# A change to a kernel

A Trainium2 kernel in raw Bass. Each change is traced through the code before it is run; then its result is given, and at the end why.

## The inputs

From the reference program:

~~~python
kernel_name = 'mk_flamingo_gated_d1_seqx_r4_5d6da5'
~~~

The reference program's inputs, by name, type and shape:

~~~text
x: float32 [4, 1024, 256]
ctx_1024: float32 [4, 154, 256]
g_xattn: float32 [1]
g_ffn: float32 [1]
L0_xattn_Wk: float32 [256, 256]
L0_xattn_Wv: float32 [256, 256]
L0_xattn_Wq: float32 [256, 256]
L0_xattn_Wo: float32 [256, 256]
L0_xattn_p_params: float32 [16, 9]
L0_ffn_gate_w: float32 [8, 256]
L0_ffn_correction_bias: float32 [8]
L0_ffn_Wg: float32 [8, 256, 128]
L0_ffn_Wu: float32 [8, 256, 128]
L0_ffn_Wd: float32 [8, 128, 256]
L0_ffn_Wg_s: float32 [256, 128]
L0_ffn_Wu_s: float32 [256, 128]
L0_ffn_Wd_s: float32 [128, 256]
~~~

## The kernel

This version passes the check below. Parts that the changes do not touch are left out, as marked.

~~~python
from contextlib import ExitStack
import concourse.bass as bass
import numpy as np
from concourse import mybir
F32 = mybir.dt.float32
F32R = mybir.dt.float32r
ALU = mybir.AluOpType
ACT = mybir.ActivationFunctionType
AX_X = mybir.AxisListType.X
P = 128
B, S, D = 4, 1024, 256
KL = 154
K1 = KL - P
KPAD = 160
H, HD = 16, 16
DIST = 4
E, I = 8, 128
NT = S // P
C = D // P
HALF = 512
NSTK = H // 2
PAIR = 2 * KL
SW = PAIR + 2 * DIST
NG = H // 4
SCALE = HD ** -0.5
EPS = 1e-5
NEG = -1e30
NE1 = E + 1
ROUTE_SCALE = 2.5
CONST = {}
# ... lines 31 to 36 left out
NKEPT = CONST["ident"][0]
NCONST = _at
# ... lines 39 to 41 left out
    def put(name, value):
        lo, hi = CONST[name]
        c[:, lo:hi] = value
# ... lines 45 to 64 left out
def attention(nc, outer, ctx, x1, tg, t):
    def sb(name, shape, dt=F32, where=ctx):
        return where.enter_context(nc.sbuf_tensor(name, shape, dt))
    def sem(name):
        return outer.enter_context(nc.semaphore(name))
    TU = NT // 2
    gates = sb("gates", [P, 2], where=outer)
    wo = sb("wo", [P, 2, D], where=outer)
# ... lines 73 to 75 left out
    raw = sb("raw", [P, NG, HALF], where=outer)
# ... lines 77 to 79 left out
    wk, wv = sb("wk", [P, C, NSTK, 96]), sb("wv", [P, C, D])
# ... lines 81 to 83 left out
    cst = sb("cst", [P, NKEPT])
    def con(name, p0=0, p1=P):
        lo, hi = CONST[name]
        return cst[p0:p1, lo:hi]
    rel = sb("rel", [P, 2 * DIST + 1])
# ... lines 89 to 104 left out
    tp = sb("tp", [P, H, 32])
    mx, nm = sb("mx", [P, NT, H]), sb("nm", [P, NT, 2 * H])
    mt = sb("mt", [2 * H, HALF], F32R)
    wq = raw[:, 0, :].rearrange("p (c d) -> p c d", c=C)
    den_d = nc.dram_tensor("den_d", (4, NG * HALF), F32).ap()
    rden_d = nc.dram_tensor("rden_d", (4, NG * HALF), F32).ap()
    W = [ctx.enter_context(nc.psum_tensor(f"work{i}", [P, HALF], F32)) for i in range(2)]
    SM = ctx.enter_context(nc.psum_tensor("smax", [P, 2, HALF], F32))
    STP = ctx.enter_context(nc.psum_tensor("sT", [P, 2, HALF], F32))
    ST = [STP[:, i, :] for i in range(2)]
    M_START = (SM, STP)
    OT = [ctx.enter_context(nc.psum_tensor(f"oT{i}", [P, HALF], F32)) for i in range(2)]
    x_in, w_in, c_in = [sem(f"x_in{i}") for i in range(B)], sem("w_in"), sem("ctx_in")
    const_set, pool_set, wq_set, rel_set = sem("const_set"), sem("pool_set"), sem("wq_set"), sem("rel_set")
    rel_step = sem("rel_step")
    waited = sem("waited")
    g_set = sem("g_set")
    stat_s, mv_s, veps_s, rstd_s, xn_s = sem("stat"), sem("mv"), sem("veps"), sem("rstd"), sem("xn")
    xT_ps, xT_hi, work_free = sem("xT_ps"), sem("xT_hi"), sem("work_free")
    k_ps, kp_s, kh_s, kl_s, v_ps = sem("k_ps"), sem("kp"), sem("k_hi"), sem("k_lo"), sem("v_ps")
    q_ps, q_hi = sem("q_ps"), sem("q_hi")
    ks_in, k2_s, v_s = [sem(f"ks_in{g}") for g in range(NG)], sem("k2"), sem("v")
    qs_in, ms_in = [[sem(f"qs_in{h}{part}") for part in range(2)] for h in range(2)], sem("ms_in")
    sm_ps, sx_s, mx_s = sem("scores_ps"), sem("sx"), sem("mx")
    relc_s, d_s, sadd_s, sub_s = sem("relc"), sem("d"), sem("sadd"), sem("sub")
    nmh_s, nm_s, mT_ps, mT_s = sem("nm_hi"), sem("nm"), sem("mT_ps"), sem("mT")
    st_ps, exp_s, pv_ps, raw_s = sem("sT_ps"), sem("exp"), sem("pv_ps"), sem("raw")
    shift_in, den_out, den_in, rden_s, rden_out, rden_in = sem("shift_in"), sem("den_out"), sem("den_in"), sem("rden"), sem("rden_out"), sem("rden_in")
    at_s, y_ps = sem("at"), sem("y_ps")
    NI = 20
    NW0, NWORK = 13, 18
    X_USE, V_USE, Q_USE, K_USE, M_USE, Y_USE = (0, 11), 2, (3, 13), 5, (8, 15), (9, 16)
    K_PARTS = (range(0, 3), range(3, 6), range(6, 8))
    K_STEP, K_READ = (12, 13, 13, 14, 15, 16, 17, 17), (14, 17, 18)
    M0, NM = 3, TU * NSTK // 2
    def m_tile(h, p):
        return (0, 2, 1, 3)[p // NG] if h == 0 else TU + p // NG
    def m_stacks(p):
        s = 2 * (0, 2, 1, 3)[p % NG]
        return slice(s, s + 2)
    def body(unit, b, first=False, last=False):
        unit(b, 0, not first, not last)
        unit(b, 1, True, not last)
    def batches(eng, unit):
        body(unit, 0, first=True)
        with eng.Fori(0, B - 2) as k:
            body(unit, k + 1)
        body(unit, B - 1, last=True)
    def scores_done(eng):
        eng.wait_ge(st_ps, NI * 2 * B)
    def exp_done(eng):
        eng.wait_ge(exp_s, NI * 2 * B)
    def raw_done(eng):
        eng.wait_ge(raw_s, NG * 2 * B)
    def residual_done(eng):
        eng.wait_ge(work_free, NW0 + NWORK * B + Y_USE[0] + 2)
    def sync(sp, load_weights):
        sp.dma_start(x1[:, 0:NT, :], t["x"][0]).then_inc(x_in[0], 16)
        for dst, src in ((cst[:], t["cst"][:, 0:NKEPT]), (raw[:, 1, 0:2 * P], t["cst"][:, NKEPT:NKEPT + 2 * P]),
                         (rel[:], t["rel"]), (gates[:], t["gates"]),
                         (raw[:, 0, :], t["wq"].rearrange("p c d -> p (c d)")), (wk[:], t["wk"]), (wv[:], t["wv"]),
                         (wo[:], t["wo"])):
            sp.dma_start(dst, src).then_inc(w_in, 16)
        sp.dma_start(ctxb[:], t["ctx"][0]).then_inc(c_in, 16)
        sp.wait_ge(w_in, 8 * 16)
        for i in range(1, B):
            sp.dma_start(x1[:, i * NT:(i + 1) * NT, :], t["x"][i]).then_inc(x_in[i], 16)
        def q_stack(h, part):
            n = slice(h * HALF, (h + 1) * HALF)
            for r, src in enumerate((qh, ql, qh)):
                for i in (2 * part, 2 * part + 1):
                    sp.dma_start(qs[32 * r:32 * r + 32, i::4, n].bitcast(F32),
                                 src[32 * i:32 * i + 32, :, :].bitcast(F32)).then_inc(qs_in[h][part], 16)
        def k_stack(g):
            sp.dma_start(ks[0:96, 2 * g:2 * g + 2, :].bitcast(F32), km[:, 2 * g:2 * g + 2, 0:PAIR].bitcast(F32))\
                .then_inc(ks_in[g], 16)
        def m_stack(b, h):
            q0 = HALF // 2 if h == 0 else 0
            sp.wait_ge(mT_s, 2 * b + h + 1)
            sp.dma_start(qs[96:128, :, h * HALF + q0:(h + 1) * HALF].bitcast(F32),
                         mt[:, q0:HALF].unsqueeze(1).broadcast_to([32, NSTK, HALF - q0]).bitcast(F32)).then_inc(ms_in, 16)
        def divisors(u):
            sp.wait_ge(raw_s, NG * (u + 1))
            sp.dma_start(den_d.rearrange("j (g n) -> j g n", g=NG), raw[HD::32, :, :]).then_inc(den_out, 16)
            sp.wait_ge(den_out, 16 * (u + 1))
            sp.dma_start(dent[:], den_d.rearrange("j (p n) -> (j p) n", p=32)).then_inc(den_in, 16)
            for j in range(4):
                sp.dma_start(raw[32 * j + HD:32 * j + 32, 0:2, :], raw[32 * j:32 * j + HD, 2:4, :]).then_inc(shift_in, 16)
            sp.wait_ge(rden_s, u + 1)
            sp.dma_start(rden_d.rearrange("j (p n) -> (j p) n", p=32), dent[:]).then_inc(rden_out, 16)
            sp.wait_ge(rden_out, 16 * (u + 1))
            for j in range(4):
                for k in range(2):
                    sp.dma_start(at[32 * j + HD * k:32 * j + HD * (k + 1), :, :].rearrange("p g n -> p (g n)"),
                                 rden_d[j:j + 1, 2 * k * HALF:2 * (k + 1) * HALF].broadcast_to([HD, 2 * HALF]))\
                        .then_inc(rden_in, 16)
        def unit(b, h, carry, ahead):
            u = 2 * b + h
            if h == 0 and ahead:
# ... lines 204 to 222 left out
            if h == 0 and not ahead:
                for part in range(2):
                    sp.wait_ge(qs_in[1][part], 16 * 6 * B)
                load_weights()
            if h == 0:
# ... lines 228 to 233 left out
        for part in range(2):
# ... lines 235 to 237 left out
            k_stack(g)
        sp.wait_ge(work_free, 12)
        for part in range(2):
            q_stack(1, part)
        m_stack(0, 0)
        batches(sp, unit)
        divisors(2 * B - 1)
    def gpsimd(pool):
        nc.gpsimd.memset(va[:], 0.0).then_inc(pool_set, 1)
        nc.gpsimd.memset(vb[:], 0.0).then_inc(pool_set, 1)
        nc.gpsimd.memset(tp[:], 0.0).then_inc(pool_set, 1)
        nc.gpsimd.memset(k2[:].bitcast(F32), 0.0).then_inc(pool_set, 1)
        pool.wait_ge(w_in, 8 * 16)
        def rstd_of(u):
            pool.wait_ge(mv_s, TU * (u + 1))
            nc.gpsimd.tensor_tensor(veps[:], mv[:, :, 1], con("eps"), ALU.add).then_inc(veps_s, 1)
            pool.wait_ge(veps_s, u + 1)
            nc.gpsimd.tensor_tensor(rstd[:], veps[:], con("mhalf"), ALU.pow).then_inc(rstd_s, 1)
        def short_chunk(b):
            pool.wait_ge(kl_s, 2 * (b + 1))
            pool.nop().then_inc(waited, 1)
            for par in range(2):
                src = km[:, par::2, 0:PAIR].rearrange("p s (j k) -> p s j k", j=2)[:, :, :, P:KL]
                dst = k2[0:96, par::2, :].rearrange("p s (q k) -> p s q k", q=4)[:, :, 2 * par:2 * par + 2, 0:K1]
                nc.gpsimd.tensor_copy(dst, src).then_inc(k2_s, 1)
        def values(use):
            pool.wait_ge(work_free, use + 1)
            pool.nop().then_inc(waited, 1)
            nc.gpsimd.tensor_copy(va[:, :, 0:HD], vs[:, 0:D].rearrange("p (h d) -> p h d", h=H)).then_inc(v_s, 1)
            strip = con("strip").unsqueeze(1).unsqueeze(3).broadcast_to([P, NG, 4, HD])
            nc.gpsimd.tensor_tensor(vb[:, :, :, 0:HD], strip,
                                    vs[:, D:D + 64].rearrange("p (g d) -> p g d", g=NG).unsqueeze(2)
                                    .broadcast_to([P, NG, 4, HD]), ALU.mult).then_inc(v_s, 1)
        def near(b, start):
            for i, (dt, band, width) in enumerate(((d0, "band0", P), (d1, "band1", 32))):
                n = 6 * b + 3 * i
                pool.wait_ge(sx_s, 8 * b + 4 * (i + 1))
                if i == 0 and not start:
                    pool.wait_ge(sadd_s, 4 * b)
                if not (i == 0 and start):
                    pool.wait_ge(d_s, 3 * b + i)
                pool.nop().then_inc(waited, 1)
                src = sx[:, i, :, PAIR:SW].rearrange("p s (j d) -> p s j d", j=2)
                nc.gpsimd.tensor_copy(relc[:].rearrange("p (s j) d -> p s j d", j=2), src).then_inc(relc_s, 1)
                pool.wait_ge(relc_s, 2 * b + i + 1)
                rot = con("rot").rearrange("p (r d) -> p r d", r=4).unsqueeze(1).broadcast_to([P, H, 4, DIST])
                nc.gpsimd.tensor_tensor(rotc[:], relc[:].unsqueeze(2).broadcast_to([P, H, 4, DIST]), rot,
                                        ALU.mult).then_inc(rel_step, 1)
                pool.wait_ge(rel_step, n + 1)
                nc.gpsimd.tensor_tensor(rotc[:, :, :, 0:2], rotc[:, :, :, 0:2], rotc[:, :, :, 2:4],
                                        ALU.add).then_inc(rel_step, 1)
                pool.wait_ge(rel_step, n + 2)
                nc.gpsimd.tensor_tensor(relr[:], rotc[:, :, :, 0], rotc[:, :, :, 1], ALU.add).then_inc(rel_step, 1)
                pool.wait_ge(rel_step, n + 3)
                nc.gpsimd.tensor_tensor(
                    dt[:].rearrange("p h (a r) -> p h a r", r=4),
                    relr[:].unsqueeze(2).broadcast_to([P, H, width // 4, 4]),
                    con(band).rearrange("p (a r) -> p a r", r=4).unsqueeze(1).broadcast_to([P, H, width // 4, 4]),
                    ALU.mult).then_inc(d_s, 1)
            pool.wait_ge(d_s, 3 * b + 2)
            nc.gpsimd.tensor_tensor(d1[:], d1[:], con("causal1").unsqueeze(1).broadcast_to([P, H, 32]),
                                    ALU.add).then_inc(d_s, 1)
        def unit(b, h, carry, ahead):
            u = 2 * b + h
            if ahead:
                rstd_of(u + 2)
            if carry and h == 0:
                pool.wait_ge(pv_ps, NG * u)
                values(NW0 + NWORK * (b - 1) + V_USE)
            if h == 1 and ahead:
                near(b + 1, False)
                pool.wait_ge(st_ps, NI * (u + 1))
                short_chunk(b + 1)
        rstd_of(0)
        rstd_of(1)
        short_chunk(0)
        values(7)
        near(0, True)
        batches(pool, unit)
    def scalar(act):
        act.wait_ge(w_in, 8 * 16)
        nc.scalar.activation(tg[:], gates[:], ACT.Tanh).then_inc(g_set, 1)
        nc.scalar.copy(idr[:], raw[:, 1, 0:P]).then_inc(const_set, 1)
        nc.scalar.mul(wqh[:], wq, SCALE).then_inc(wq_set, 1)
        def constants_late():
            nc.scalar.copy(cmask[:], raw[:, 1, P:2 * P]).then_inc(const_set, 1)
            act.wait_ge(rel_set, 3)
            for r, src in enumerate((relh, relh, rell)):
                nc.scalar.copy(km[32 * r:32 * r + 32, :, PAIR:SW],
                               src[0:32, :, :].rearrange("p j d -> p (j d)").unsqueeze(1)
                               .broadcast_to([32, NSTK, 2 * DIST])).then_inc(const_set, 1)
        def selectors():
            act.wait_ge(pool_set, 4)
            for par in range(2):
                nc.scalar.copy(k2[96:128, par::2, :].rearrange("p s (q k) -> p s q k", q=4)[:, :, 2 * par:2 * par + 2, 0:K1],
                               con("head", 96, 128).rearrange("p (s j) -> p s j", j=2)[:, par::2, :].unsqueeze(3)
                               .broadcast_to([32, NG, 2, K1])).then_inc(const_set, 1)
            nc.scalar.copy(ks[96:128, :, :].rearrange("p s (j k) -> p s j k", j=2),
                           con("head", 96, 128).rearrange("p (s j) -> p s j", j=2).unsqueeze(3)
                           .broadcast_to([32, NSTK, 2, KL])).then_inc(const_set, 1)
        def x_hi(u, use):
            for c in range(C):
                act.wait_ge(xT_ps, 2 * u + c + 1)
                nc.scalar.copy(xth[:, c, :], W[(use + c) % 2][:]).then_inc(xT_hi, 1)
        def k_hi(b, start):
            act.wait_ge(kp_s, 3 * (b + 1))
            if not start:
                act.wait_ge(sm_ps, 2 * NM * b)
                act.wait_ge(k2_s, 2 * b)
                for g in range(NG):
                    act.wait_ge(ks_in[g], 16 * b)
            for j in range(2):
                nc.scalar.mul(km[:, :, j * KL:(j + 1) * KL], kp, con("odd", 0, 96)[:, j:j + 1]).then_inc(kh_s, 1)
        def q_out(u, use, chunks=range(C)):
            for c in chunks:
                act.wait_ge(q_ps, 2 * u + c + 1)
                nc.scalar.copy(qh[:, c, :], W[(use + c) % 2][:]).then_inc(q_hi, 1)
        def near(b, p, bank=SM):
            act.wait_ge(sm_ps, 2 * NM * b + p + 1)
            nc.scalar.copy(sx[:, m_tile(0, p), m_stacks(p), :], bank[:, :, 0:SW]).then_inc(sx_s, 1)
        def raw_out(u, g, start=False):
            act.wait_ge(pv_ps, NG * u + g + 1)
            if not start:
                act.wait_ge(at_s, 2 * (u - 1) + g % 2 + 1)
            nc.scalar.copy(raw[:, g, :], OT[g % 2][:]).then_inc(raw_s, 1)
        def unit(b, h, carry, ahead):
            u = 2 * b + h
            for i in range(NI):
# ... lines 366 to 375 left out
                if i == 11 and ahead:
                    for part in range(2):
                        act.wait_ge(qs_in[1 - h][part], 16 * 6 * (b + h + 1))
                if i in (11, 13) and ahead:
                    q_out(u + 2, NW0 + Q_USE[h], ((i - 11) // 2,))
# ... lines 381 to 383 left out
                    if i >= M0 and i - M0 < NM and m_tile(0, i - M0) < 2:
                        near(b + 1, i - M0)
                if i in (14, 17, 19):
                    raw_out(u, (14, 17, 19).index(i), start=not carry)
                if ahead and h == 0 and i == 19:
                    k_hi(b + 1, False)
        x_hi(0, 0)
        q_out(0, 2)
        constants_late()
        k_hi(0, True)
        x_hi(1, 8)
        selectors()
        for part in range(2):
            act.wait_ge(qs_in[0][part], 16 * 6)
        q_out(1, 10)
        for p in range(NM):
            if m_tile(0, p) < 2:
                near(0, p, M_START[p % 2])
        batches(act, unit)
        raw_out(2 * B - 1, 3)
    def vector(dve):
        dve.wait_ge(pool_set, 4)
        nc.vector.memset(va[:, :, HD:HD + 1], 1.0)
        for j in range(4):
            last_one = nc.vector.memset(vb[32 * j:32 * j + K1, :, j, HD:HD + 1], 1.0)
        last_one.then_inc(pool_set, 1)
        def norm_stats(b, h):
            u = 2 * b + h
            for i in range(TU):
                nc.vector.bn_stats(stats[:, i, :], x1[:, b * NT + TU * h + i, :]).then_inc(stat_s, 1)
            dve.wait_ge(stat_s, TU * (u + 1))
            dve.nop().then_inc(waited, 1)
            for i in range(TU):
                nc.vector.bn_aggr(mv[:, i, :], stats[:, i, :]).then_inc(mv_s, 1)
        def normalised(b, h, tiles=range(TU), start=False):
            u = 2 * b + h
            dve.wait_ge(rstd_s, u + 1)
            if not start:
                dve.wait_ge(xT_ps, 2 * u)
            for i in tiles:
                nc.vector.tensor_scalar(xn[:, i, :], x1[:, b * NT + TU * h + i, :], mv[:, i, 0:1], rstd[:, i:i + 1],
                                        ALU.subtract, ALU.mult).then_inc(xn_s, 1)
        def x_lo(u, use):
            for c in range(C):
                dve.wait_ge(xT_hi, 2 * u + c + 1)
                nc.vector.tensor_tensor(xtl[:, c, :], W[(use + c) % 2][:], xth[:, c, :], ALU.subtract)\
                    .then_inc(work_free, 1)
        def q_lo(u, use, chunks=range(C)):
            for c in chunks:
                dve.wait_ge(q_hi, 2 * u + c + 1)
                nc.vector.tensor_tensor(ql[:, c, :], W[(use + c) % 2][:], qh[:, c, :], ALU.subtract)\
                    .then_inc(work_free, 1)
        def k_in(b, use, part):
            stk = K_PARTS[part]
            dve.wait_ge(k_ps, 3 * b + part + 1)
            nc.vector.tensor_scalar(kp[:, stk.start:stk.stop, :],
                                    W[use % 2][0:96, 0:len(stk) * KL].rearrange("p (s k) -> p s k", s=len(stk)),
                                    rel[0:96, 2 * DIST:], None, ALU.add).then_inc(kp_s, 1)
            dve.wait_ge(kp_s, 3 * b + part + 1)
            nc.vector.nop().then_inc(work_free, 1)
        def v_in(b, use, start):
            dve.wait_ge(v_ps, b + 1)
            if not start:
                dve.wait_ge(v_s, 2 * b)
            nc.vector.tensor_copy(vs[:], W[use % 2][:, 0:D + 64]).then_inc(work_free, 1)
        def k_lo(b):
            for j in range(2):
                lo = km[64:96, :, j * KL:(j + 1) * KL]
                dve.wait_ge(kh_s, 2 * b + j + 1)
                nc.vector.scalar_tensor_tensor(lo, kp[64:96, :, :], con("odd", 64, 96)[:, j:j + 1], lo,
                                               ALU.mult, ALU.subtract).then_inc(kl_s, 1)
        def maximum(b, h, p, bank=SM):
            dve.wait_ge(sm_ps, NM * (2 * b + h) + p + 1)
            stk = m_stacks(p)
            nc.vector.reduce_max(mx[:, m_tile(h, p), 2 * stk.start:2 * stk.stop].rearrange("p (s j) -> p s j", s=2),
                                 bank[:, :, 0:PAIR].rearrange("p s (j k) -> p s j k", j=2), AX_X).then_inc(mx_s, 1)
        def by_stack(ap):
            return ap.rearrange("p (s j) k -> p s j k", j=2)
        def over(ap, n):
            return ap.rearrange("p (s j) -> p s j", j=2).unsqueeze(3).broadcast_to([P, NSTK, 2, n])
        def tile0(b, part):
            keys = sx[:, 0, :, 0:PAIR].rearrange("p s (j k) -> p s j k", j=2)[:, :, :, 0:P]
            if part == 0:
                dve.wait_ge(d_s, 3 * b + 1)
                nc.vector.tensor_tensor(keys, keys, by_stack(d0[:]), ALU.add).then_inc(sadd_s, 1)
            elif part == 1:
                dve.wait_ge(sadd_s, 4 * b + 1)
                nc.vector.reduce_max(mx[:, 0, :], keys, AX_X).then_inc(sadd_s, 1)
            else:
                dve.wait_ge(sadd_s, 4 * b + 2)
                nc.vector.tensor_tensor(keys, keys, over(mx[:, 0, :], P), ALU.subtract).then_inc(sub_s, 1)
# ... lines 475 to 489 left out
        def minus_max(b, h, start=False):
            r = slice(2 if h == 0 else TU, TU * (h + 1))
            dve.wait_ge(mx_s, 24 * b + (8 if h == 0 else 24))
            if not start:
                dve.wait_ge(mT_ps, 2 * b + h)
            nc.vector.tensor_scalar(nm[:, r, 0:H].bitcast(F32R), mx[:, r, :], -1.0, None, ALU.mult).then_inc(nmh_s, 1)
            dve.wait_ge(nmh_s, 2 * b + h + 1)
            nc.vector.scalar_tensor_tensor(nm[:, r, H:2 * H], mx[:, r, :], -1.0, nm[:, r, 0:H],
                                           ALU.mult, ALU.subtract).then_inc(nm_s, 1)
        def max_out(b, h, use, start=False):
            u = 2 * b + h
            q0 = HALF // 2 if h == 0 else 0
            dve.wait_ge(mT_ps, u + 1)
            if not start:
                dve.wait_ge(ms_in, 16 * u)
            nc.vector.tensor_copy(mt[:, q0:HALF], W[use % 2][0:32, q0:HALF]).then_inc(mT_s, 1)
            dve.wait_ge(mT_s, u + 1)
            nc.vector.nop().then_inc(work_free, 1)
        def reciprocals(u):
            dve.wait_ge(den_in, 16 * (u + 1))
            nc.vector.reciprocal(dent[:], dent[:]).then_inc(rden_s, 1)
        def divide(u, groups=range(2)):
            dve.wait_ge(rden_in, 128 * (u + 1))
            dve.wait_ge(shift_in, 64 * (u + 1))
            for g in groups:
                nc.vector.tensor_tensor(at[:, g, :], raw[:, g, :], at[:, g, :], ALU.mult).then_inc(at_s, 1)
        def residual(b, h, pr, use):
            dve.wait_ge(y_ps, 2 * (2 * b + h) + pr + 1)
            tile = b * NT + TU * h + 2 * pr
            xs = x1[:, bass.ds(tile, 2), :]
            nc.vector.scalar_tensor_tensor(xs, W[use % 2][:].rearrange("p (t d) -> p t d", t=2), tg[:, 0:1], xs,
                                           ALU.mult, ALU.add).then_inc(work_free, 1)
        def unused(n, b, use):
            dve.wait_ge(work_free, NW0 + NWORK * b + use)
            dve.sem_inc(work_free, n)
        def unit(b, h, carry, ahead):
# ... lines 526 to 528 left out
            for i in range(NI):
# ... lines 530 to 533 left out
                    norm_stats(b + 1, h)
                if i in (3, 4) and ahead:
                    normalised(b + 1, h, (2 * (i - 3), 2 * (i - 3) + 1))
                if i == 6 and ahead:
                    x_lo(u + 2, NW0 + X_USE[h])
                if i in K_READ and ahead and h == 0:
                    part = K_READ.index(i)
                    k_in(b + 1, NW0 + K_USE + part, part)
                if i == 10 and ahead and h == 0:
                    v_in(b + 1, NW0 + V_USE, False)
                if i == 9 and carry:
                    reciprocals(u - 1)
                if i in (13, 14) and carry:
                    divide(u - 1, (i - 13,))
                if diagonal and i in (10, 11, 12):
                    tile0(b + 1, i - 10)
                if i in (11, 13) and ahead:
                    q_lo(u + 2, NW0 + Q_USE[h], ((i - 11) // 2,))
                if i == 12 and not ahead:
                    unused(M_USE[h] - X_USE[h], b, X_USE[h])
                if i == 18:
                    if h == 0 or ahead:
                        minus_max(mb, mh)
                        if diagonal:
                            tile1(b + 1, 0)
                        max_out(mb, mh, NW0 + M_USE[h])
                    else:
                        unused(1, b, M_USE[h])
                if i == 19:
                    if diagonal:
                        tile1(b + 1, 1)
                        tile1(b + 1, 2)
                    if h == 0 and ahead:
                        k_lo(b + 1)
                    if carry:
                        for pr in range(2):
                            residual(b - 1 + h, 1 - h, pr, NW0 + Y_USE[h] + pr)
                    else:
                        unused(2, b, Y_USE[h])
        dve.wait_ge(x_in[0], 16)
        norm_stats(0, 0)
        dve.wait_ge(w_in, 8 * 16)
        dve.wait_ge(wq_set, 1)
        nc.vector.scalar_tensor_tensor(wql[:], wq, SCALE, wqh[:], ALU.mult, ALU.subtract).then_inc(wq_set, 1)
        nc.vector.tensor_scalar(reld[:], rel[:, DIST:2 * DIST], rel[:, 2 * DIST:], None, ALU.subtract)\
            .then_inc(rel_set, 1)
        dve.wait_ge(rel_set, 1)
        for j in range(2):
            nc.vector.tensor_scalar(relm[:, j, :], reld[:], con("odd")[:, j:j + 1], None, ALU.mult)
            last_one = nc.vector.tensor_scalar(relh[:, j, :], reld[:], con("odd")[:, j:j + 1], None, ALU.mult)
        last_one.then_inc(rel_set, 1)
        dve.wait_ge(rel_set, 2)
        nc.vector.tensor_tensor(rell[:], relm[:], relh[:], ALU.subtract).then_inc(rel_set, 1)
        normalised(0, 0, start=True)
        x_lo(0, 0)
        norm_stats(0, 1)
        q_lo(0, 2)
        normalised(0, 1)
        for part in range(3):
            k_in(0, 4 + part, part)
        v_in(0, 7, True)
        k_lo(0)
        x_lo(1, 8)
        q_lo(1, 10)
        for p in range(NM):
            if m_tile(0, p) >= 2:
                maximum(0, 0, p, M_START[p % 2])
            if p == 8:
                for part in range(3):
                    tile0(0, part)
        minus_max(0, 0, start=True)
        max_out(0, 0, 12, start=True)
        for part in range(3):
            tile1(0, part)
        for i in range(1, B):
            dve.wait_ge(x_in[i], 16)
        dve.wait_ge(g_set, 1)
        batches(dve, unit)
        def last_residual():
            unused(Y_USE[0], B, 0)
            for pr in range(2):
                residual(B - 1, 1, pr, NW0 + Y_USE[0] + pr)
        return lambda: reciprocals(2 * B - 1), lambda: divide(2 * B - 1), last_residual
    def tensor(pe):
        pe.wait_ge(w_in, 8 * 16)
        pe.wait_ge(wq_set, 2)
        ident = idr[:].bitcast(F32)
        pe.wait_ge(const_set, 1)
        def work(b, use):
            pe.wait_ge(work_free, NW0 + NWORK * b + use - 1)
            return W[(NW0 + use) % 2]
        START = NWORK - NW0
        def transposes(u, b, use, chunks=range(C)):
            for c in chunks:
                if not (isinstance(u, int) and u == 0):
                    pe.wait_ge(work_free, NW0 + NWORK * b + use + c - 1)
                w = W[(NW0 + use + c) % 2]
                pe.wait_ge(xn_s, TU * (u + 1))
                for j in range(TU):
                    last_one = nc.tensor.transpose(w[:, j * P:(j + 1) * P], xn[:, j, c * P:(c + 1) * P], ident)
                last_one.then_inc(xT_ps, 1)
        def keys(b, use_b, use, stacks=range(NSTK)):
            for s in stacks:
                part, k = s // 3, s % 3
                if k == 0:
                    pe.wait_ge(c_in, 16 * (b + 1))
                    pe.wait_ge(work_free, NW0 + NWORK * use_b + use + part - 1)
                for c in range(C):
                    last_one = nc.tensor.matmul(W[(NW0 + use + part) % 2][0:96, k * KL:(k + 1) * KL], wk[:, c, s, :],
                                                ctxb[:, c, 0:KL], start=(c == 0), stop=(c == C - 1))
                if s + 1 == K_PARTS[part].stop:
                    last_one.then_inc(k_ps, 1)
        def values_in(b, use_b, use, parts=range(5)):
            for part in parts:
                if part == 0:
                    pe.wait_ge(c_in, 16 * (b + 1))
                    pe.wait_ge(work_free, NW0 + NWORK * use_b + use - 1)
                w = W[(NW0 + use) % 2]
                j = part - 1
                for c in range(C):
                    if part == 0:
                        nc.tensor.matmul(w[:, 0:D], ctxb[:, c, 0:P], wv[:, c, :], start=(c == 0), stop=(c == C - 1))
                    else:
                        last_one = nc.tensor.matmul(w[32 * j:32 * j + 32, D:D + 64], ctxb[:, c, P:KPAD],
                                                    wv[:, c, :].rearrange("p (g j d) -> p g j d", g=NG, j=4)[:, :, j, :],
                                                    start=(c == 0), stop=(c == C - 1))
                if part == 4:
                    last_one.then_inc(v_ps, 1)
        def queries(use_b, x_use, use, pieces=range(4)):
            for m, c in (divmod(piece, C) for piece in pieces):
                if c == 0:
                    pe.wait_ge(work_free, NW0 + NWORK * use_b + x_use + 2)
                    pe.wait_ge(work_free, NW0 + NWORK * use_b + use + m - 1)
                w = W[(NW0 + use + m) % 2]
                for k, (wa, xa) in enumerate(((wql, xth), (wqh, xtl), (wqh, xth))):
                    last_one = nc.tensor.matmul(w[:], wa[:, c, m * P:(m + 1) * P], xa[:, c, :],
                                                start=(c == 0 and k == 0), stop=(c == C - 1 and k == 2))
                if c == C - 1:
                    last_one.then_inc(q_ps, 1)
        def max_scores(b, h, p):
            tile = m_tile(h, p)
            if p in (0, 2):
                pe.wait_ge(qs_in[h][p // 2], 16 * 6 * (b + 1))
            if h == 0 and p == 0:
                pe.wait_ge(kl_s, 2 * (b + 1))
# ... lines 679 to 691 left out
        def pair_scores(tile, p, bank):
            width = SW if tile < 2 else PAIR
            stk = m_stacks(p)
            for k, s in enumerate(range(stk.start, stk.stop)):
                last_one = nc.tensor.matmul(bank[:, k, 0:width], qs[0:96, s, tile * P:(tile + 1) * P], km[:, s, 0:width],
                                            start=True, stop=True)
                if tile == 0:
                    last_one = nc.tensor.matmul(bank[:, k, 0:PAIR].rearrange("p (j k) -> p j k", j=2)[:, :, 0:P], idr[:],
                                                cmask[:].unsqueeze(1).broadcast_to([P, 2, P]), start=False, stop=True,
                                                skip_group_check=True)
            last_one.then_inc(sm_ps, 1)
        def max_T(b, h, use_b, use):
            w = work(use_b, use)
            pe.wait_ge(nm_s, 2 * b + h + 1)
            for j in range(2 - 2 * h, TU):
                last_one = nc.tensor.transpose(w[0:32, j * P:(j + 1) * P], nm[:, TU * h + j, :], ident)
            last_one.then_inc(mT_ps, 1)
# ... lines 709 to 756 left out
        def project(b, h, pr, use_b, use):
            pe.wait_ge(at_s, 2 * (2 * b + h + 1))
            w = work(use_b, use)
            for k in range(2):
                j = 2 * pr + k
                for g in range(2):
                    last_one = nc.tensor.matmul(w[:, k * D:(k + 1) * D], at[:, g, j * P:(j + 1) * P], wo[:, g, :],
                                                start=(g == 0), stop=(g == 1))
            last_one.then_inc(y_ps, 1)
        def unit(b, h, carry, ahead):
            u = 2 * b + h
            start = h == 0 and not carry
            for i in range(NI):
# ... lines 770 to 780 left out
                if i in (9, 10, 11, 12) and ahead:
                    queries(b, X_USE[h], Q_USE[h], (i - 9,))
                if ahead and h == 0:
                    keys(b + 1, b, K_USE, [s for s in range(NSTK) if K_STEP[s] == i])
                if i == 19:
                    if h == 0 or ahead:
                        max_T(b + h, 1 - h, b, M_USE[h])
                    if carry:
                        for pr in range(2):
                            project(b - 1 + h, 1 - h, pr, b, Y_USE[h] + pr)
        transposes(0, -1, START)
        queries(-1, START, START + 2)
        keys(0, -1, START + 4)
        values_in(0, -1, START + 7)
        transposes(1, -1, START + 8)
        queries(-1, START + 8, START + 10)
        pe.wait_ge(pool_set, 5)
        pe.wait_ge(const_set, 5)
        for p in range(NM):
            if p in (0, 2):
                pe.wait_ge(qs_in[0][p // 2], 16 * 6)
            if p == 0:
                pe.wait_ge(kl_s, 2)
            if 2 <= p < 6:
                pe.wait_ge(sx_s, p - 1)
            elif 6 <= p < 10:
                pe.wait_ge(mx_s, p - 5)
            elif 10 <= p < 14:
                pe.wait_ge(sx_s, p - 5)
            elif p >= 14:
                pe.wait_ge(mx_s, p - 9)
            pair_scores(m_tile(0, p), p, M_START[p % 2])
# ... lines 813 to 817 left out
        def finish():
            for pr in range(2):
                project(B - 1, 1, pr, B, Y_USE[0] + pr)
        return finish
    return sync, gpsimd, scalar, vector, tensor, scores_done, exp_done, raw_done, residual_done
def experts(nc, ctx, x1, tg, t, out, attend):
    (attend_sync, attend_gpsimd, attend_scalar, attend_vector, attend_tensor, scores_done, exp_done, raw_done,
     residual_done) = attend
    def sb(name, shape, dt=F32):
        return ctx.enter_context(nc.sbuf_tensor(name, shape, dt))
    def sem(name):
        return ctx.enter_context(nc.semaphore(name))
    TB = HALF // P
    NBLK = B * S // HALF
    NR = 2 * E + 1
    XW = 2 * C * I + D
    wx = sb("wx", [P, NE1, XW])
    cst = sb("cst2", [P, NCONST])
    def con(name, p0=0, p1=P):
        lo, hi = CONST[name]
        return cst[p0:p1, lo:hi]
# ... lines 839 to 861 left out
    R = 3
    sg = sb("sg", [P, R, HALF])
    hh, hl = sb("hh", [P, R, HALF], F32R), sb("hl", [P, R, HALF], F32R)
    def bank(name):
        return ctx.enter_context(nc.psum_tensor(name, [P, HALF], F32))
    PY = [bank("py0"), bank("py1")]
    PG = [bank("pg0"), bank("pg1")]
    PM, PC = bank("pm"), bank("pc")
    PU = [bank("pu0"), bank("pu1")]
    w_in, c_in = [sem(f"wx_in{e}") for e in range(NE1)], sem("const_in")
# ... lines 872 to 876 left out
    sg_s, gu_ps, gu_free, cb_ps, h_done = sem("silu_set"), sem("gate_up_ps"), sem("gate_up_free"), sem("cw_ps"), sem("hidden_done")
    waited = sem("waited_b")
    hh_s, hl_done, hid_free = sem("hidden_hi"), sem("hidden_lo_done"), sem("hidden_free")
    fin_s, out_s, y_ps = sem("fin"), sem("out_stored"), sem("y_ps_b")
    block = ctx.enter_context(nc.Block())
    RG = 2
    PER = 2 * NE1
    NROUTE = 20
    LAST = NBLK // 2 - 1
    def turns(eng, item):
        item(0, 0, False)
        item(0, 1, False)
        with eng.Fori(0, LAST) as k:
            for i in range(2, PER + 2):
                item(k, i, False)
        for i in range(2, PER):
            item(LAST, i, True)
    def place(k, i, last):
        return 2 * k + i // NE1, i % NE1, not (last and i >= NE1)
    @block.sync
    def _(sp):
        def load_weights():
            for dst, src in ((cst[:], t["cst"]), (bias[:], t["bias"]), (gw[:], t["gw"])):
                sp.dma_start(dst, src).then_inc(c_in, 16)
            for e in range(NE1):
                sp.dma_start(wx[:, e, :], t["wx"][:, e, :]).then_inc(w_in[e], 16)
        attend_sync(sp, load_weights)
        with sp.Fori(0, NBLK) as n:
            sp.wait_ge(fin_s, 2 * (n + 1))
            sp.nop().then_inc(waited, 1)
            sp.dma_start(out[n], x1[:, bass.ds(n * TB, TB), :]).then_inc(out_s, 16)
        sp.wait_ge(out_s, 16 * NBLK)
    @block.gpsimd
    def _(pool):
        attend_gpsimd(pool)
        scores_done(pool)
        nc.gpsimd.memset(gst[:].bitcast(F32), 0.0).then_inc(gst_s, 1)
        nc.gpsimd.memset(cwc[:], 1.0).then_inc(gst_s, 1)
        pool.sem_inc(hl_done, R)
        pool.wait_ge(c_in, 3 * 16)
        def rstd_of(n):
            pool.wait_ge(mv_s, TB * (n + 1))
            nc.gpsimd.tensor_tensor(veps[:], mv[:, :, 1], con("eps"), ALU.add).then_inc(veps_s, 1)
            pool.wait_ge(veps_s, n + 1)
            nc.gpsimd.tensor_tensor(rstd[:], veps[:], con("mhalf"), ALU.pow).then_inc(rstd_s, 1)
        def hidden_lo(k, i):
            m = PER * k + i
            pool.wait_ge(hh_s, m + 1)
            pool.wait_ge(hid_free, m + 1)
            nc.gpsimd.tensor_tensor(hl[:, i % R, :], sg[:, i % R, :], hh[:, i % R, :], ALU.subtract).then_inc(hl_done, 1)
        def item(k, i, last):
            n, e, ahead = place(k, i, last)
            hidden_lo(k, i)
            if not last and e == NE1 - 1:
                rstd_of(n + 2)
# ... lines 932 to 935 left out
    def _(act):
# ... lines 937 to 943 left out
        def x_hi(n, slot, chunks=range(C)):
            if not (isinstance(n, int) and n == 0):
                act.wait_ge(gu_ps, 1 + NE1 * (n - 1))
            for c in chunks:
                act.wait_ge(t_ps, 2 * n + c + 1)
                nc.scalar.copy(xh[:, slot, c, :], PM[:]).then_inc(t_hi, 1)
        def scores(n):
            act.wait_ge(lg_ps, n + 1)
            act.wait_ge(route, NROUTE * n)
            nc.scalar.activation(sc[:], PM[:, 0:TB * E].rearrange("p (t e) -> p t e", t=TB), ACT.Sigmoid)\
                .then_inc(sc_s, 1)
        def silu(k, i):
            m = PER * k + i
            act.wait_ge(gu_ps, 1 + m + 1)
            act.wait_ge(hl_done, m + 1)
            nc.scalar.activation(sg[:, i % R, :], PG[i % RG][:], ACT.Silu).then_inc(sg_s, 1)
        def hidden_hi(k, i):
            m = PER * k + i
            act.wait_ge(h_done, m + R + 1)
            act.wait_ge(hid_free, m + 1)
            nc.scalar.copy(hh[:, i % R, :], sg[:, i % R, :]).then_inc(hh_s, 1)
        def item(k, i, last):
            n, e, ahead = place(k, i, last)
            if not (last and i == PER - 1):
                silu(k, i + 1)
            hidden_hi(k, i)
            if ahead and e in (1, 2):
                x_hi(n + 1, (i // NE1 + 1) % 2, (e - 1,))
            if ahead and e == 4:
                scores(n + 1)
        for e in range(NE1):
            if e == 1:
                x_hi(0, 0)
            act.wait_ge(w_in[e], 16)
            nc.scalar.copy(wxh[:, e, :], wx[:, e, :]).then_inc(w_hi, 1)
            if e == 4:
# ... lines 980 to 983 left out
    def _(dve):
# ... lines 985 to 995 left out
        def norm_stats(n):
            for i in range(TB):
                nc.vector.bn_stats(stats[:, i, :], x1[:, n * TB + i, :]).then_inc(stat_s, 1)
            dve.wait_ge(stat_s, TB * (n + 1))
            dve.nop().then_inc(waited, 1)
            for i in range(TB):
                nc.vector.bn_aggr(mv[:, i, :], stats[:, i, :]).then_inc(mv_s, 1)
        def normalised(n):
            dve.wait_ge(rstd_s, n + 1)
            dve.wait_ge(t_ps, 2 * n)
            for i in range(TB):
                nc.vector.tensor_scalar(xn[:, i, :], x1[:, n * TB + i, :], mv[:, i, 0:1], rstd[:, i:i + 1],
                                        ALU.subtract, ALU.mult).then_inc(xn_s, 1)
        def x_lo(n, slot, chunks=range(C)):
            for c in chunks:
                dve.wait_ge(t_hi, 2 * n + c + 1)
                nc.vector.tensor_tensor(xl[:, slot, c, :], PM[:], xh[:, slot, c, :], ALU.subtract).then_inc(misc_free, 1)
        def router_out(n):
            dve.wait_ge(gl_ps, n + 1)
            dve.wait_ge(lg_ps, n)
            nc.vector.tensor_copy(lgT[:], PM[0:2 * E, :]).then_inc(misc_free, 1)
        def routing(n, part):
            at = [0 if part == 0 else 8]
            def step(ins):
                ins.then_inc(route, 1)
                at[0] += 1
                dve.wait_ge(route, NROUTE * n + at[0])
            def along(ap, axis, shape):
                return ap.unsqueeze(axis).broadcast_to(shape)
            def lower(k):
                return con(f"lower{k}").rearrange("p (a b) -> p a b", a=k).unsqueeze(1).broadcast_to([P, TB, k, k])
# ... lines 1027 to 1055 left out
        def weights_in(n, slot):
            dve.wait_ge(ct_ps, n + 1)
            if not (isinstance(n, int) and n == 0):
                dve.wait_ge(cb_ps, 1 + NE1 * (n - 1))
            nc.vector.tensor_copy(cwt[:, slot, :], PM[0:NR, :]).then_inc(misc_free, 1)
        def product(k, i):
            m = PER * k + i
            dve.wait_ge(sg_s, m + 1)
            nc.vector.tensor_tensor(sg[:, i % R, :], PU[i % RG][:], sg[:, i % R, :], ALU.mult).then_inc(gu_free, 1)
            dve.wait_ge(gu_free, m + RG + 1)
            dve.wait_ge(cb_ps, 1 + m + 1)
            dve.wait_ge(hl_done, m + 1)
            nc.vector.tensor_tensor(sg[:, i % R, :], PC[:], sg[:, i % R, :], ALU.mult).then_inc(h_done, 1)
        def residual(n):
            for pr in range(2):
                if pr == 0:
                    dve.wait_ge(y_ps, n + 1)
                else:
                    dve.wait_ge(hid_free, NE1 * (n + 1) + R)
                xs = x1[:, bass.ds(n * TB + 2 * pr, 2), :]
                nc.vector.scalar_tensor_tensor(xs, PY[pr][:].rearrange("p (t d) -> p t d", t=2), tg[:, 1:2], xs,
                                               ALU.mult, ALU.add).then_inc(fin_s, 1)
# ... lines 1078 to 1126 left out
        def split3(a, b):
            return ((a[0], b[1]), (a[1], b[0]), (a[0], b[0]))
        def transposes(n, chunks=range(C)):
            for c in chunks:
                pe.wait_ge(misc_free, 4 * n + c + 1)
                if c == 0:
                    pe.wait_ge(xn_s, TB * (n + 1))
                for j in range(TB):
                    last = nc.tensor.transpose(PM[:, j * P:(j + 1) * P], xn[:, j, c * P:(c + 1) * P], ident)
                last.then_inc(t_ps, 1)
        def router(n, slot):
            pe.wait_ge(misc_free, 4 * n + 3)
            for c in range(C):
                for k, xa in enumerate((xl, xh)):
                    last = nc.tensor.matmul(PM[:], gst[:, c, :], xa[:, slot, c, :], start=(c == 0 and k == 0),
                                            stop=(c == C - 1 and k == 1))
            last.then_inc(gl_ps, 1)
        def logits(n):
            pe.wait_ge(misc_free, 4 * n + 4)
            for j in range(TB):
                last = nc.tensor.matmul(PM[:, j * E:(j + 1) * E], lgT[:, j * P:(j + 1) * P],
                                        con("expert", 0, 2 * E)[:, 0:E], start=True, stop=True)
            last.then_inc(lg_ps, 1)
        def weights_T(n):
            pe.wait_ge(sc_s, n + 1)
            pe.wait_ge(route, NROUTE * (n + 1))
            for j in range(TB):
                last = nc.tensor.transpose(PM[0:NR, j * P:(j + 1) * P], cwc[:, j, :], ident)
            last.then_inc(ct_ps, 1)
# ... lines 1156 to 1169 left out
        def weight(k, i):
            m = PER * k + i
            u, e = divmod(i % PER, NE1)
            pe.wait_ge(h_done, m + R)
            if e == 0:
                pe.wait_ge(misc_free, 4 * (2 * k + i // NE1 + 1) + 1)
            nc.tensor.matmul(PC[:], selr[:, e, :], cwt[:, u, :], start=True, stop=True).then_inc(cb_ps, 1)
# ... lines 1177 to 1220 left out
def program(nc, t, out):
    with ExitStack() as outer:
        x1 = outer.enter_context(nc.sbuf_tensor("x1", [P, B * NT, D], F32))
        tg = outer.enter_context(nc.sbuf_tensor("tg", [P, 2], F32))
        with ExitStack() as ctx:
            attend = attention(nc, outer, ctx, x1, tg, t)
        experts(nc, outer, x1, tg, t, out, attend)
def kernel(x, ctx_1024, g_xattn, g_ffn, L0_xattn_Wk, L0_xattn_Wv, L0_xattn_Wq, L0_xattn_Wo, L0_xattn_p_params,
# ... lines 1229 to 1232 left out
    def rows(w):
        return w.reshape(C, P, -1).transpose(1, 0, 2)
# ... lines 1235 to 1237 left out
    wo = np.asarray(L0_xattn_Wo).T.reshape(2, 2, 4, HD, D)
# ... lines 1239 to 1245 left out
    arrays = {
# ... lines 1247 to 1249 left out
        "rel": np.tile(np.asarray(L0_xattn_p_params), (P // HD, 1)),
        "gates": np.tile(np.concatenate([np.asarray(g_xattn), np.asarray(g_ffn)])[None], (P, 1)),
        "wq": rows(np.asarray(L0_xattn_Wq).T),
        "wk": np.tile(rows(np.asarray(L0_xattn_Wk).T).reshape(P, C, NSTK, 1, 32), (1, 1, 1, 3, 1)).reshape(P, C, NSTK, 96),
        "wv": rows(np.asarray(L0_xattn_Wv).T),
        "wo": wo.transpose(2, 0, 3, 1, 4).reshape(P, 2, D),
        "bias": np.tile(np.asarray(L0_ffn_correction_bias)[None], (P, 1)),
# ... lines 1257 to 1261 left out
    t = {name[3:]: nc.dram_tensor(name, a.shape, F32, kind="ExternalInput").ap() for name, a in arrays.items()}
    t["x"] = t["x"].rearrange("(b t p) d -> b p t d", b=B, p=P)
    out = nc.dram_tensor("out", (B * S, D), F32, kind="ExternalOutput").ap()
# ... lines 1265 to 1268 left out
~~~

## The check

Each version is built for the chip and then run in the instruction-level simulator with its race detector on. The run must end, and the outputs must be finite and agree with the reference within bounds. A version can fail by a data race, a semaphore race, a deadlock, NaN or inf, wrong values, a read of memory that it has not written, or a refusal by the build. The simulator fills memory that was never written with NaN and refuses most reads of bytes that still belong to an earlier tile.

## Change 1, to the kernel above

~~~diff
--- before.py
+++ after.py
@@ -115,6 +115,7 @@
     M_START = (SM, STP)
     OT = [ctx.enter_context(nc.psum_tensor(f"oT{i}", [P, HALF], F32)) for i in range(2)]
     x_in, w_in, c_in = [sem(f"x_in{i}") for i in range(B)], sem("w_in"), sem("ctx_in")
+    kv_in, x_first = sem("wk_wv_wo_in"), sem("x_first_half_in")
     const_set, pool_set, wq_set, rel_set = sem("const_set"), sem("pool_set"), sem("wq_set"), sem("rel_set")
     rel_step = sem("rel_step")
     waited = sem("waited")
@@ -159,14 +160,17 @@
     def residual_done(eng):
         eng.wait_ge(work_free, NW0 + NWORK * B + Y_USE[0] + 2)
     def sync(sp, load_weights):
-        sp.dma_start(x1[:, 0:NT, :], t["x"][0]).then_inc(x_in[0], 16)
-        for dst, src in ((cst[:], t["cst"][:, 0:NKEPT]), (raw[:, 1, 0:2 * P], t["cst"][:, NKEPT:NKEPT + 2 * P]),
-                         (rel[:], t["rel"]), (gates[:], t["gates"]),
-                         (raw[:, 0, :], t["wq"].rearrange("p c d -> p (c d)")), (wk[:], t["wk"]), (wv[:], t["wv"]),
-                         (wo[:], t["wo"])):
+        for dst, src in ((cst[:], t["cst"][:, 0:NKEPT]), (raw[:, 1, 0:2 * P], t["cst"][:, NKEPT:NKEPT + 2 * P])):
+            sp.dma_start(dst, src).then_inc(w_in, 16)
+        sp.dma_start(x1[:, 0:TU, :], t["x"][0][:, 0:TU, :]).then_inc(x_first, 16)
+        for dst, src in ((raw[:, 0, :], t["wq"].rearrange("p c d -> p (c d)")), (rel[:], t["rel"]), (gates[:], t["gates"])):
             sp.dma_start(dst, src).then_inc(w_in, 16)
         sp.dma_start(ctxb[:], t["ctx"][0]).then_inc(c_in, 16)
-        sp.wait_ge(w_in, 8 * 16)
+        sp.dma_start(wk[:], t["wk"]).then_inc(kv_in, 16)
+        sp.dma_start(wv[:], t["wv"]).then_inc(kv_in, 16)
+        sp.dma_start(x1[:, TU:NT, :], t["x"][0][:, TU:NT, :]).then_inc(x_in[0], 16)
+        sp.dma_start(wo[:], t["wo"]).then_inc(kv_in, 16)
+        sp.wait_ge(kv_in, 3 * 16)
         for i in range(1, B):
             sp.dma_start(x1[:, i * NT:(i + 1) * NT, :], t["x"][i]).then_inc(x_in[i], 16)
         def q_stack(h, part):
@@ -247,7 +251,7 @@
         nc.gpsimd.memset(vb[:], 0.0).then_inc(pool_set, 1)
         nc.gpsimd.memset(tp[:], 0.0).then_inc(pool_set, 1)
         nc.gpsimd.memset(k2[:].bitcast(F32), 0.0).then_inc(pool_set, 1)
-        pool.wait_ge(w_in, 8 * 16)
+        pool.wait_ge(w_in, 5 * 16)
         def rstd_of(u):
             pool.wait_ge(mv_s, TU * (u + 1))
             nc.gpsimd.tensor_tensor(veps[:], mv[:, :, 1], con("eps"), ALU.add).then_inc(veps_s, 1)
@@ -315,7 +319,7 @@
         near(0, True)
         batches(pool, unit)
     def scalar(act):
-        act.wait_ge(w_in, 8 * 16)
+        act.wait_ge(w_in, 5 * 16)
         nc.scalar.activation(tg[:], gates[:], ACT.Tanh).then_inc(g_set, 1)
         nc.scalar.copy(idr[:], raw[:, 1, 0:P]).then_inc(const_set, 1)
         nc.scalar.mul(wqh[:], wq, SCALE).then_inc(wq_set, 1)
@@ -393,10 +397,11 @@
         k_hi(0, True)
         x_hi(1, 8)
         selectors()
-        for part in range(2):
-            act.wait_ge(qs_in[0][part], 16 * 6)
-        q_out(1, 10)
         for p in range(NM):
+            if p == NM // 2:
+                for part in range(2):
+                    act.wait_ge(qs_in[0][part], 16 * 6)
+                q_out(1, 10)
             if m_tile(0, p) < 2:
                 near(0, p, M_START[p % 2])
         batches(act, unit)
@@ -543,10 +548,10 @@
                     v_in(b + 1, NW0 + V_USE, False)
                 if i == 9 and carry:
                     reciprocals(u - 1)
-                if i in (13, 14) and carry:
-                    divide(u - 1, (i - 13,))
-                if diagonal and i in (10, 11, 12):
-                    tile0(b + 1, i - 10)
+                if i in ((12, 13) if h else (13, 14)) and carry:
+                    divide(u - 1, (i - 13 + h,))
+                if diagonal and i in (9, 10, 11):
+                    tile0(b + 1, i - 9)
                 if i in (11, 13) and ahead:
                     q_lo(u + 2, NW0 + Q_USE[h], ((i - 11) // 2,))
                 if i == 12 and not ahead:
@@ -570,9 +575,9 @@
                             residual(b - 1 + h, 1 - h, pr, NW0 + Y_USE[h] + pr)
                     else:
                         unused(2, b, Y_USE[h])
-        dve.wait_ge(x_in[0], 16)
+        dve.wait_ge(x_first, 16)
         norm_stats(0, 0)
-        dve.wait_ge(w_in, 8 * 16)
+        dve.wait_ge(w_in, 5 * 16)
         dve.wait_ge(wq_set, 1)
         nc.vector.scalar_tensor_tensor(wql[:], wq, SCALE, wqh[:], ALU.mult, ALU.subtract).then_inc(wq_set, 1)
         nc.vector.tensor_scalar(reld[:], rel[:, DIST:2 * DIST], rel[:, 2 * DIST:], None, ALU.subtract)\
@@ -586,16 +591,18 @@
         nc.vector.tensor_tensor(rell[:], relm[:], relh[:], ALU.subtract).then_inc(rel_set, 1)
         normalised(0, 0, start=True)
         x_lo(0, 0)
+        q_lo(0, 2)
+        dve.wait_ge(x_in[0], 16)
         norm_stats(0, 1)
-        q_lo(0, 2)
         normalised(0, 1)
         for part in range(3):
             k_in(0, 4 + part, part)
         v_in(0, 7, True)
         k_lo(0)
         x_lo(1, 8)
-        q_lo(1, 10)
         for p in range(NM):
+            if p == NM // 2:
+                q_lo(1, 10)
             if m_tile(0, p) >= 2:
                 maximum(0, 0, p, M_START[p % 2])
             if p == 8:
@@ -615,7 +622,7 @@
                 residual(B - 1, 1, pr, NW0 + Y_USE[0] + pr)
         return lambda: reciprocals(2 * B - 1), lambda: divide(2 * B - 1), last_residual
     def tensor(pe):
-        pe.wait_ge(w_in, 8 * 16)
+        pe.wait_ge(w_in, 5 * 16)
         pe.wait_ge(wq_set, 2)
         ident = idr[:].bitcast(F32)
         pe.wait_ge(const_set, 1)
@@ -790,13 +797,15 @@
                             project(b - 1 + h, 1 - h, pr, b, Y_USE[h] + pr)
         transposes(0, -1, START)
         queries(-1, START, START + 2)
+        pe.wait_ge(kv_in, 3 * 16)
         keys(0, -1, START + 4)
         values_in(0, -1, START + 7)
         transposes(1, -1, START + 8)
-        queries(-1, START + 8, START + 10)
         pe.wait_ge(pool_set, 5)
         pe.wait_ge(const_set, 5)
         for p in range(NM):
+            if p == NM // 2:
+                queries(-1, START + 8, START + 10)
             if p in (0, 2):
                 pe.wait_ge(qs_in[0][p // 2], 16 * 6)
             if p == 0:
~~~

### Trace

1. The hunks, in order.
 - Two new semaphores, `kv_in` and `x_first`.
 - `sync` start: `w_in` now counts cst, two raw parts, rel and gates. wk, wv and wo count on `kv_in`. `x1` of batch 0 is loaded in halves on `x_first` and `x_in[0]`. SP waits `kv_in` 48.
 - Pool, ACT, DVE and PE wait `w_in` for 5*16.
 - ACT start: `q_out(1, 10)` and its `qs_in[0]` waits move into the NM loop at p == 8.
 - DVE unit: `divide` at i = 12, 13 for h = 1; `tile0` at i = 9, 10, 11.
 - DVE start: `x_first` wait, `q_lo(0, 2)` before `norm_stats(0, 1)`, `q_lo(1, 10)` into the loop at p == 8.
 - PE start: `kv_in` wait before `keys`, and `queries` for unit 1 into the loop at p == 8.

2. Do the `w_in` totals match? The first loop issues 2 transfers (cst, raw[:,1]), the second 3 (raw[:,0], rel, gates): 5 × 16 = 80. Every waiter asks for 80, the whole total, so no partial sum can meet it. The Trainium skill's DMA page warns that an intermediate value does not tell which bytes landed; 80 of 80 and 48 of 48 are both full counts. `gates` is read by `tg` on ACT, `rel` by `reld` and `k_in`, `wq` by ACT and DVE, `con(...)` by Pool: all after 80.

3. Who reads wk, wv and wo? `keys` and `values_in` on PE, after `pe.wait_ge(kv_in, 3 * 16)`; `project` is later on that queue. No earlier PE line touches them: `transposes(0)` uses xn and ident, `queries` uses wqh, wql, xth, xtl. Closed.

4. Who reads x1 of batch 0? `norm_stats(0, 0)` and `normalised(0, 0)` touch tiles 0..3, TU = 8 // 2 = 4, and `x_first` covers 0:4. `norm_stats(0, 1)` and `normalised(0, 1)` touch 4..7 after `dve.wait_ge(x_in[0], 16)`. Both slices of `t["x"][0]`, seen as [p, t, d], have shape [128, 4, 256], equal to the destination.

5. Does SP lose an order by no longer waiting for `w_in`? Later `load_weights` may overwrite the space of cst and rel. SP passes `sp.wait_ge(work_free, 12)`, whose increments come from DVE after its own 80 wait, so those first transfers precede anything SP issues afterwards. The x, wo, tg and gates buffers are in `outer`.

6. Does moving `norm_stats(0, 1)` behind `q_lo(0, 2)` disturb mv, rstd or Pool? DVE: `normalised(0, 0)`, `x_lo(0)` (waits xT_hi 1, 2), `q_lo(0)` (waits q_hi 1, 2), then stats. xT_hi follows xT_ps, which follows `xn_s` 4, so the reads of mv and rstd by unit 0 are finished. Pool's `rstd_of(1)` waits mv_s 8 and only starts later. The chain to q_hi 2 needs PE `queries` (work_free 2) and ACT `q_out(0)`; neither needs unit 1's statistics. No cycle.

7. The `work_free` sequence at the start: x_lo 1, 2; q_lo 3, 4; k_in 5, 6, 7; v_in 8; x_lo(1) 9, 10; q_lo(1) 11, 12; max_out 13. The order is unchanged, so positions keep their meaning. START = 5. PE `queries(-1, 13, 15)` waits 13-18+13+2 = 10, then 9 for m = 0 and 10 for m = 1. Banks are (13+15+m) % 2 = 0, 1, freed by x_lo(1). The score banks are SM and STP, so W is not touched by `pair_scores`.

8. Can the start loop deadlock? NM = 4*8//2 = 16; `m_tile(0, p)` is 0 for p 0..3, 2 for 4..7, 1 for 8..11, 3 for 12..15.
 - PE p 0..3: needs qs_in[0], kl_s 2, and sx_s 1, 2 for p = 2, 3. ACT serves `near` 0..3 after `selectors`, with no wait on unit 1's queries.
 - PE p 4, 5 needs sx_s 3, 4; p 6, 7 needs mx_s 1, 2. DVE serves maxima 4..7 after `x_lo(1, 8)`, whose xT_hi ACT gave before the loop.
 - p = 8: PE runs the queries (work_free 10 reached), then waits mx_s 3, which DVE gives before its p == 8. ACT `q_out` waits q_ps 3, 4; DVE `q_lo` waits q_hi 3, 4. Then `near(8)` follows.
 - p 10..13 needs sx_s 5..8, p 14, 15 needs mx_s 5, 6. DVE's `tile0(0)` at p 8 needs d_s 1, from Pool after sx_s 4.
 All advance.

9. Are qh and ql overwritten while `q_stack(0)` still reads? ACT waits both `qs_in[0]` for 96 before `q_out(1)`. DVE writes ql after q_hi 3, which follows those waits. SP's `q_stack(1)` waits work_free 12, met only after q_lo(1). The lines issuing `q_stack(0)` are partly left out, but no moved line precedes its former guard. xth and xtl of unit 1 are read by the delayed queries; the next x_hi is in the unit, where xT_ps 5 comes later on PE's queue, and matmuls complete in program order by the Trainium skill's tensor engine page.

10. `tile0` at i = 9 for diagonal units. The definition of `diagonal` is left out; `near(b + 1, False)` on Pool runs in h = 1 and ahead. Part 0 waits d_s 3(b+1)+1. Pool gives that after sx_s 8(b+1)+4, which ACT's `near` for p 0..3 produces at i = 3..6 (M0 = 3), and after earlier sadd_s, made at the previous i = 19 or the start. Pool's `rstd_of(u+2)` needs `norm_stats`, which DVE runs before i = 3. Does PE or ACT need DVE's i = 9 to reach i = 6? `x_lo` at i = 6 is earlier; `reciprocals` at i = 9 is placed before `tile0`. sx and d0 are ordered by the d_s wait. Parts 1 and 2 wait sadd_s 1 and 2 of the batch, in sequence. Nothing written to mx[:, 0, :] is read by `minus_max` (rows from 2). The remaining reads in `max_scores` are left out.

11. `divide` for h = 1: i = 12 gives index 12-13+1 = 0, i = 13 gives 1; h = 0 gives 13, 14 → 0, 1. Both groups once each. Waits rden_in 128u and shift_in 64u depend on SP's `divisors(u - 1)`, needing raw_s and `rden_s` from i = 9. Could SP be held by a DVE step now behind `divide`? The q_lo chunks are at i = 11 and 13; the old divide lay after chunk 0 and before chunk 1, and so does the new one. The divisors chain waits on no maximum in its printed lines; SP's unit order is partly left out. In the last unit, `unused` at i = 12 now follows the divide; its positions are for PE's later projections, which need at_s anyway. raw_out at i = 14 still waits at_s.

12. All increments are sourced from one engine or full DMA totals; operands are unchanged in kind, and growth is two semaphores. The riskiest item is the delayed unit 1 queries inside the score loop, closed by work_free 10 and the `qs_in[0]` waits before `q_out`; the weaker point is the earlier divide against SP lines not printed. No fault found; the forecast is a pass.

Verdict before the run: it passes the check (chance of passing: 88 in 100).

### Result

The version passed the check.

## Why change 1 passed

A near version failed with a semaphore race:

~~~text
SemaphoreRace: DVE (I-1841) waits for semaphore $100 x_in0 >= 16, which can be met by SP (I-54) (incremented it to 16) and also by SP (I-61) (incremented it to 32): on hardware the wait may pass after either.
~~~

From that version to this one (the hunks that bear on the fault; 4 others are left out):

~~~diff
--- before.py
+++ after.py
@@ -116,5 +116,5 @@
     OT = [ctx.enter_context(nc.psum_tensor(f"oT{i}", [P, HALF], F32)) for i in range(2)]
     x_in, w_in, c_in = [sem(f"x_in{i}") for i in range(B)], sem("w_in"), sem("ctx_in")
-    kv_in = sem("wk_wv_wo_in")
+    kv_in, x_first = sem("wk_wv_wo_in"), sem("x_first_half_in")
     const_set, pool_set, wq_set, rel_set = sem("const_set"), sem("pool_set"), sem("wq_set"), sem("rel_set")
     rel_step = sem("rel_step")
@@ -163,5 +163,5 @@
         for dst, src in ((cst[:], t["cst"][:, 0:NKEPT]), (raw[:, 1, 0:2 * P], t["cst"][:, NKEPT:NKEPT + 2 * P])):
             sp.dma_start(dst, src).then_inc(w_in, 16)
-        sp.dma_start(x1[:, 0:TU, :], t["x"][0][:, 0:TU, :]).then_inc(x_in[0], 16)
+        sp.dma_start(x1[:, 0:TU, :], t["x"][0][:, 0:TU, :]).then_inc(x_first, 16)
         for dst, src in ((raw[:, 0, :], t["wq"].rearrange("p c d -> p (c d)")), (rel[:], t["rel"]), (gates[:], t["gates"])):
             sp.dma_start(dst, src).then_inc(w_in, 16)
@@ -575,5 +576,5 @@
                     else:
                         unused(2, b, Y_USE[h])
-        dve.wait_ge(x_in[0], 16)
+        dve.wait_ge(x_first, 16)
         norm_stats(0, 0)
         dve.wait_ge(w_in, 5 * 16)
@@ -592,5 +593,5 @@
         x_lo(0, 0)
         q_lo(0, 2)
-        dve.wait_ge(x_in[0], 2 * 16)
+        dve.wait_ge(x_in[0], 16)
         norm_stats(0, 1)
         normalised(0, 1)
~~~

The easiest break is the split load of batch 0's `x1`. Its halves are two transfers issued by SP with no wait between them. In the near version both used `.then_inc(x_in[0], 16)`, while DVE waited `x_in[0]` for 16 before `norm_stats(0, 0)` and for 2 * 16 before `norm_stats(0, 1)`.

The message names that first wait: `x_in0 >= 16` can be met by I-54, which made it 16, and by I-61, which made it 32. The Trainium skill's DMA page gives the rule: two DMAs in flight should not share a semaphore when a wait counts only the first, because early engine completions of the second can fill the first's count. Tiles 0..3 could then be read before they land.

Here the first half counts on `x_first` and the second on `x_in[0]`, one transfer of 16 each. `dve.wait_ge(x_first, 16)` guards tiles 0..3 and `dve.wait_ge(x_in[0], 16)` guards 4..7, so each wait asks for a full total. The other load waits that the change sets also ask for full totals: 5 * 16 = 80 on `w_in` and 3 * 16 = 48 on `kv_in`.

The delayed unit 1 queries keep their guards on the operands and banks: `work_free` 10, then 9 and 10. The pass covers the simulator; a chip was not run.

The trace in hindsight. Step 4 decided it, with step 12's "full DMA totals"; neither counted `x_first` or `x_in[0]` out, and step 12 ranked the queries as riskier.

Step 11 is false: "the old divide lay after chunk 0 and before chunk 1, and so does the new one". Old group 1 ran at i = 14, after q_lo's second chunk at i = 13; for h = 1 it now runs at i = 13 ahead of that chunk.

Step 12 is false: "All increments are sourced from one engine". `wq_set` and `pool_set` are each incremented by two engines, ordered by waits of 1 and 4.

Steps 9, 10 and 11 rested partly on left-out lines; the pass settles their doubts for the simulator only.

To carry over. When one load is split into transfers with separate early waits, check that each transfer in flight has its own semaphore, or that every wait asks for the full total of all transfers sharing it, except those ordered after the wait or after the increments it counts.
